# A change to a kernel

A Trainium2 kernel in raw Bass. Each change is traced through the code before it is run; then its result is given, and at the end why.

## The inputs

From the reference program:

~~~python
kernel_name = 'mk_flamingo_gated_d2_seqx_r8_7586e9'
~~~

The reference program's inputs, by name, type and shape:

~~~text
x: float32 [64, 64, 256]
ctx_512: float32 [64, 64, 64]
g_xattn: float32 [2]
g_ffn: float32 [2]
L0_ffn_gate_w: float32 [1024, 256]
L0_ffn_gate_b: float32 [1024]
L0_ffn_val_w: float32 [1024, 256]
L0_ffn_val_b: float32 [1024]
L0_ffn_out_w: float32 [256, 1024]
L0_ffn_out_b: float32 [256]
L1_xattn_Wq: float32 [2048, 256]
L1_xattn_w_kc_q: float32 [16, 128, 192]
L1_xattn_w_kc_kv: float32 [16, 128, 64]
L1_xattn_W_qr: float32 [16, 192, 64]
L1_xattn_W_kr: float32 [16, 64, 64]
L1_xattn_Wo: float32 [256, 2048]
L1_ffn_gate_w: float32 [8, 256]
L1_ffn_gate_b: float32 [8]
L1_ffn_bias: float32 [8]
L1_ffn_w1: float32 [8, 176, 256]
L1_ffn_b1: float32 [8, 176]
L1_ffn_w2: float32 [8, 256, 176]
L1_ffn_b2: float32 [8, 256]
~~~

## The kernel

This version passes the check below. Parts that the changes do not touch are left out, as marked.

~~~python
from contextlib import ExitStack
import numpy as np
import concourse.bass as bass
from concourse import mybir
ALU = mybir.AluOpType
ACT = mybir.ActivationFunctionType
AX = mybir.AxisListType
F32 = mybir.dt.float32
F16 = mybir.dt.float16
BF16 = mybir.dt.bfloat16
P = 128
BATCH, SEQ, D = 64, 64, 256
TILES = BATCH * SEQ // P
CD = 64
EPS = 1e-5
HID = 1024
HEADS1 = 16
KD, CQ, RR = 128, 192, 64
PAIRS1 = HEADS1 // 2
EXPERTS, EH = 8, 176
EB = EXPERTS * EH // P
ROUND0 = 1536.0
MAGIC = float(2 ** 23 + 0x6600)
S_Q = 2.0 ** 6
S_X = 2.0 ** 8
S_K = 2.0 ** 4
S_A = 2.0 ** 8
S_L = 2.0 ** 6
S_P = 8.0
S_R = 2.0 ** 20
S_C = 2.0 ** 6
S_B = 2.0 ** 6
S_W1 = 2.0 ** 6
S_H = 2.0 ** 6
S_W2 = 2.0 ** 6
BIG = float(1.5 * 2 ** 23)
def tiles_loop(eng, depth, stages):
    def iteration(n, parity, static):
        for lag, stage in stages:
            t = n - lag
            if static and not 0 <= t < TILES:
                continue
            stage(t, (parity - lag) % 2, (not static) or t >= 2)
    first = depth + 2 + depth % 2
    for n in range(first):
        iteration(n, n % 2, True)
    with eng.Fori(first, TILES - 1, 2) as n:
        iteration(n, 0, False)
        iteration(n + 1, 1, False)
    for n in range(TILES, TILES + depth):
        iteration(n, n % 2, True)
def build(nc, d, out, last_phase=4):
    with ExitStack() as ctx:
        def sb(name, shape, dt=F32):
            return ctx.enter_context(nc.sbuf_tensor(name, shape, dt))
        def sem(name):
            return ctx.enter_context(nc.semaphore(name))
# ... lines 58 to 91 left out
        before = sb("before", [P, 8, 8])
        b2s = sb("b2s", [EXPERTS, D])
        sel3 = sb("sel3", [24, EB, P], BF16)
        ARENA = 17 * 1024 + 256
        arena = sb("arena", [P, ARENA])
        bank = [ctx.enter_context(nc.psum_tensor(f"bank{i}", [P, 512], F32)) for i in range(8)]
        class Arena:
            def __init__(self):
                self.at = 0
# ... lines 101 to 115 left out
            def __init__(self, ph, mem, scale):
                self.scale = scale
                self.base = ph * TILES
                self.stat, self.mv, self.ve, self.rs = (
                    mem.take([2, 6]), mem.take([2, 2]), mem.take([2, 1]), mem.take([2, 1]))
                self.out = mem.take([2, D])
        passed = sem("passed")
        def held(eng, s, value):
            eng.wait_ge(s, value)
            eng.sem_inc(passed, 1)
        def stats(v, ln, t, p):
            v.bn_stats(ln.stat[:, p, :], xs[:, t, :]).then_inc(ln.bn, 1)
            held(v, ln.bn, ln.base + t + 1)
            v.bn_aggr(ln.mv[:, p, :], ln.stat[:, p, :]).then_inc(ln.agg, 1)
            v.wait_ge(ln.agg, ln.base + t + 1)
            v.tensor_scalar(ln.ve[:, p, :], ln.mv[:, p, 1:2], EPS, ln.scale ** -2, ALU.add, ALU.mult).then_inc(ln.var, 1)
        def rstd(g, ln, t, p):
            g.wait_ge(ln.var, ln.base + t + 1)
            g.tensor_tensor(ln.rs[:, p, :], ln.ve[:, p, :], half[:, :], ALU.pow).then_inc(ln.rstd, 1)
        def normalise(v, ln, t, p):
            v.wait_ge(ln.rstd, ln.base + t + 1)
            dst, src = ln.out[:, p, :], xs[:, t, :]
            if ln is ln1:
                dst = dst.rearrange("n (g k i) -> n k g i", k=8, g=4)
                src = src.rearrange("n (k g i) -> n k g i", k=8, g=4)
            v.tensor_scalar(dst, src, ln.mv[:, p, 0:1], ln.rs[:, p, :], ALU.subtract, ALU.mult).then_inc(ln.xn, 1)
# ... lines 142 to 185 left out
        N_CONST = 16 * len(const_loads)
        N_X = 16 * 3
# ... lines 188 to 222 left out
        ln3 = Norm(2, m3, S_X)
# ... lines 224 to 248 left out
        D3 = 5
# ... lines 250 to 279 left out
        def _(sp):
# ... lines 281 to 293 left out
            def pair_weights(i, p, used):
                if used:
                    sp.wait_ge(m_be, i - 1)
                    sp.wait_ge(m_ae, i - 1)
                hs2 = bass.ts(i, 2)
                sp.dma_start(wq_in[:, p], d["Wq"][hs2].rearrange("h k i -> k h i")).then_inc(m_ld[p], 16)
                sp.dma_start(cq_in[:, p], d["Cq"][hs2].rearrange("h k q -> k h q")).then_inc(m_ld[p], 16)
                for h in range(2):
                    sp.dma_start(dq_in[:, p, h], d["Dq"][bass.ts(i, 2)][h].rearrange("(c q) r -> q c r", q=96)).then_inc(m_ld[p], 16)
                sp.dma_start(et_in[:, p], d["ET"][hs2].rearrange("h r i -> r h i")).then_inc(m_ld[p], 16)
                sp.dma_start(ckv_in[:, p], d["Ckv"][hs2].rearrange("h k i -> k h i")).then_inc(m_ld[p], 16)
                sp.dma_start(wo_in[:, p], d["WoT"][hs2].rearrange("h k o -> k h o")).then_inc(m_ld[p], 16)
# ... lines 306 to 312 left out
            if last_phase >= 3:
                sp.wait_ge(f_x, TILES)
                def context(t, p, used):
                    if used:
                        sp.wait_ge(l_k2, t - 1)
                        sp.wait_ge(l_k1, t - 1)
                    for r in range(2):
                        rows = slice(64 * r, 64 * r + 64)
                        src = d["ctxT"][:, bass.ts(t, 2), :]
                        src2 = d["ctxTs"][:, bass.ts(t, 2), :]
                        sp.dma_start(kin[rows, p, 0], src).then_inc(l_kin[p], 16)
                        sp.dma_start(kin[rows, p, 1], src2).then_inc(l_kin[p], 16)
# ... lines 325 to 331 left out
            else:
                def store(t, p, used):
                    sp.wait_ge(e_x, t + 1)
                    sp.dma_start(out[bass.ts(t, P), :], xs[:, t, :]).then_inc(e_out, 16)
                tiles_loop(sp, 0, [(0, store)])
            sp.wait_ge(e_out, 16 * TILES)
        @block.gpsimd
        def _(g):
# ... lines 340 to 348 left out
            def a_keys(t, p, used):
                if used:
                    g.wait_ge(a_s, 4 * t - 4)
                src = khT[:, bass.ts(t, 2), :]
                g.tensor_tensor(kA[:, p], src.unsqueeze(2).broadcast_to([P, 2, 8, SEQ]),
                                kvmask[:, :].unsqueeze(1).unsqueeze(3).broadcast_to([P, 2, 8, SEQ]), ALU.mult).then_inc(a_kx, 1)
                src = klT[:, bass.ts(t, 2), :]
                g.tensor_tensor(kB[:, p], src.unsqueeze(2).broadcast_to([P, 2, 8, SEQ]),
                                lomask[:, :, :].unsqueeze(3).broadcast_to([P, 2, 8, SEQ]), ALU.mult).then_inc(a_kb, 1)
            def a_values(t, p, used):
                if used:
                    held(g, a_pv, t - 1)
                g.tensor_tensor(vx[:, p].rearrange("t n (k i) -> t n k i", k=2)[:, :, :, 0:8],
                                ctx2[:, bass.ts(t, 2), :].rearrange("t b (n k i) -> t (b n) k i", n=4, k=2),
                                rowhalf[:, :].unsqueeze(1).unsqueeze(3).broadcast_to([P, 8, 2, 8]),
                                ALU.mult).then_inc(a_vx, 1)
# ... lines 365 to 367 left out
            if last_phase >= 3:
                g.wait_ge(f_x, TILES)
                def twice(x, n):
                    return x.unsqueeze(2).broadcast_to([P, 2, 2, n])
                def table(x, n):
                    return x.unsqueeze(1).broadcast_to([P, 2, 2, n])
# ... lines 374 to 409 left out
        def _(a):
# ... lines 411 to 414 left out
            for j in range(6):
# ... lines 416 to 420 left out
                else:
                    m = j - 4
                    dst = wow[:, 4 * m:4 * m + 4, :]
                a.activation(dst, src if j < 4 else src.rearrange("p (c i) -> p c i", c=4), ACT.Copy).then_inc(q_ev, 1)
            def pair_evac(i, p, used):
                for h in range(2):
                    a.wait_ge(m_y, 2 * i + h + 1)
                    a.activation(ysb[:, h, :, :], bank[0][0:96, :].rearrange("q (c i) -> q c i", c=2), ACT.Copy).then_inc(m_ye, 1)
                    a.wait_ge(m_z, 2 * i + h + 1)
                    a.activation(zsb[:, h, :], bank[1][0:RR, 0:D], ACT.Copy).then_inc(m_ze, 1)
                a.wait_ge(m_a, i + 1)
                a.activation(wA[:, 0, :, bass.ts(i, P)], bank[2][:, 0:2 * P].rearrange("p (c n) -> p c n", c=2),
                             ACT.Copy, scale=S_A).then_inc(m_ah, 1)
                a.wait_ge(m_b, i + 1)
                a.activation(wB[:, 0, i, :], bank[3][:, 0:D], ACT.Copy, scale=S_B).then_inc(m_bh, 1)
# ... lines 436 to 441 left out
            def a_nmax(t, p, used):
                a.wait_ge(a_mt, t + 1)
                if used:
                    held(a, a_s, 4 * t - 4)
                a.activation(qB[64:80, p].rearrange("p b g n -> p b (g n)"),
                             bank[3][0:16, 0:2 * P].unsqueeze(1).broadcast_to([16, 2, 2 * P]),
                             ACT.Copy, scale=-1.0 / (S_Q * S_K)).then_inc(a_nm, 1)
            def a_exps(t, p, used):
                if used:
                    held(a, a_pv, t - 1)
                for j in range(4):
                    a.wait_ge(a_s, 4 * t + j + 1)
                    a.activation(PT1[:, p, j], bank[4 + j % 2][:, :], ACT.Exp, scale=8.0 ** -0.5 / (S_Q * S_K)).then_inc(a_exp, 1)
            def a_qevac(t, p, used):
                a.wait_ge(a_qt, t + 1)
                if used:
                    held(a, a_s, 4 * t - 4)
                src = bank[0][0:64, :].rearrange("p (g b n) -> p g b n", g=4, b=2)
                a.activation(qA[0:64, p].rearrange("p b g n -> p g b n"), src, ACT.Copy).then_inc(a_qe, 1)
                a.wait_ge(a_qe, 2 * t + 1)
                a.activation(qB[0:64, p], qA[0:64, p], ACT.Copy).then_inc(a_qe, 1)
            tiles_loop(a, D1, [(3, a_nmax), (3, a_exps), (1, a_qevac)])
            if last_phase >= 2:
                a.wait_ge(a_x, TILES)
                def f_xevac(t, p, used):
                    a.wait_ge(f_tr, t + 1)
                    if used:
                        held(a, f_vp, 2 * t - 2)
                    a.activation(xqT[:, p], bank[0][:, 0:P].bitcast(F16).rearrange("p (c n) -> p c n", c=2),
                                 ACT.Copy, bias=-ROUND0).then_inc(f_xe, 1)
                def f_silu(t, p, used):
                    a.wait_ge(f_g, 2 * t + 2)
                    if used:
                        held(a, f_h, t - 1)
                    a.activation(sil[:, p], gate[:, p], ACT.Silu).then_inc(f_sil, 1)
                def f_hevac(t, p, used):
                    a.wait_ge(f_ht, t + 1)
                    if used:
                        held(a, f_o, t - 1)
                    a.activation(hqT[:, p], bank[5][:, :].bitcast(F16).rearrange("p (c n) -> p c n", c=8),
                                 ACT.Copy, bias=-ROUND0).then_inc(f_he, 1)
                tiles_loop(a, D2, [(3, f_hevac), (2, f_silu), (1, f_xevac)])
            if last_phase >= 3:
                a.wait_ge(f_x, TILES)
                def l_tevac(t, p, used):
                    a.wait_ge(l_tr, t + 1)
                    if used:
                        held(a, l_qa, 2 * t - 2)
                    a.activation(xT3[:, p, 0], bank[0][:, 0:2 * P].rearrange("p (c n) -> p c n", c=2), ACT.Copy).then_inc(l_te, 1)
                def l_qevac(j):
                    def f(t, p, used):
                        if used and j == 0:
                            held(a, l_s, 2 * t - 2)
                        a.wait_ge(l_qa, 2 * t + j + 1)
                        a.activation(qa[:, p, 0, 4 * j:4 * j + 4], bank[1][:, :].rearrange("p (c n) -> p c n", c=4),
                                     ACT.Copy, scale=S_L / (S_X * S_A)).then_inc(l_qe, 1)
                    return f
                def l_nmax(t, p, used):
                    a.wait_ge(l_mt, t + 1)
                    if used:
                        held(a, l_s, 2 * t - 2)
                    a.activation(nm3[:, p], bank[3][0:16, 0:P], ACT.Copy, scale=-1.0, bias=S_P * S_L * S_K).then_inc(l_nm, 1)
                def l_exps(b):
                    def f(t, p, used):
                        a.wait_ge(l_s, 2 * t + b + 1)
                        if used:
                            held(a, l_pl, 2 * t + b - 1)
                        elif t:
                            a.wait_ge(l_pl, 2 * t + b - 1)
                        a.activation(PTf[:, b], bank[4][:, :], ACT.Exp, scale=1.0 / (S_L * S_K)).then_inc(l_exp, 1)
                        if used and b == 0:
                            held(a, l_pv, 2 * t - 2)
                        a.wait_ge(l_exp, 2 * t + b + 1)
                        a.activation(PT3[:, p, 0, b], PTf[:, b], ACT.Copy).then_inc(l_ph, 1)
                    return f
                def l_revac(b):
                    def f(t, p, used):
                        a.wait_ge(l_rb, 2 * t + b + 1)
                        if used:
                            held(a, l_c, 2 * t + b - 1)
                        elif t:
                            a.wait_ge(l_c, 2 * t + b - 1)
                        a.activation(rb3[:, b], bank[6][:, :], ACT.Copy).then_inc(l_re, 1)
                    return f
                def l_chigh(b):
                    def f(t, p, used):
                        if used and b == 0:
                            held(a, l_o, t - 1)
                        a.wait_ge(l_c, 2 * t + b + 1)
                        a.activation(cT[:, p, 0, :, 64 * b:64 * b + 64], cf[:, p, b].rearrange("p (k n) -> p k n", k=8),
                                     ACT.Copy).then_inc(l_ch, 1)
                    return f
                tiles_loop(a, D3, [(2, l_qevac(0)), (3, l_nmax), (4, l_revac(0)), (3, l_exps(0)), (4, l_revac(1)),
                                   (1, l_tevac), (4, l_chigh(0)), (2, l_qevac(1)), (3, l_exps(1)), (4, l_chigh(1))])
            if last_phase >= 4:
                a.wait_ge(l_x, TILES)
                def e_tevac(t, p, used):
                    a.wait_ge(e_tr, t + 1)
                    if used:
                        held(a, e_h, 3 * t - 3)
                    a.activation(xT4[:, p, 0], bank[0][:, 0:2 * P].rearrange("p (c n) -> p c n", c=2), ACT.Copy).then_inc(e_te, 1)
                def e_tanh(t, p, used):
                    a.wait_ge(e_rk, t + 1)
                    if used:
                        held(a, e_cc, 6 * t - 11)
                    a.activation(th4[:, p], dif4[:, p], ACT.Tanh).then_inc(e_th, 1)
                def e_ctev(t, p, used):
                    a.wait_ge(e_ct, t + 1)
                    if used:
                        held(a, e_y, t - 1)
                    a.activation(cT16[:, p], bank[2][0:24, 0:P // 2].bitcast(BF16), ACT.Copy)
                    a.activation(cTf[:, p], bank[2][0:8, P:2 * P], ACT.Copy, scale=S_H * S_W2).then_inc(e_cte, 1)
                def e_silu(c):
                    def f(t, p, used):
                        j0, j1 = CHUNKS4[c]
                        if used and c == 0:
                            held(a, e_hf, 3 * t - 3)
                        a.wait_ge(e_h, 3 * t + c + 1)
                        for j in range(j0, j1):
                            last = a.activation(sh4[:, p, j * P:(j + 1) * P], bank[3 + (p + c) % 2][:, (j - j0) * P:(j - j0 + 1) * P],
                                                ACT.Silu, bias=b1c[:, j:j + 1], scale=1.0 / (S_X * S_W1))
                        last.then_inc(e_sl, 1)
                    return f
                tiles_loop(a, D4, [(2, e_tevac), (3, e_silu(0)), (3, e_ctev), (3, e_silu(1)), (3, e_silu(2)), (2, e_tanh)])
        @block.tensor
        def _(pe):
# ... lines 568 to 571 left out
            for j in range(6):
# ... lines 573 to 575 left out
                if j < 4:
                    k, m = j // 2, j % 2
                    pe.wait_ge(q_bf, k + 1)
                    for c in range(8):
                        last = pe.transpose(dst[:, c * P:(c + 1) * P], wqb[:, c * D + m * P:c * D + (m + 1) * P], idb[:, :])
                else:
                    m = j - 4
                    pe.wait_ge(q_bf, 3)
# ... lines 584 to 588 left out
            def pair_products(i, p, used):
                pe.wait_ge(m_ld[p], 56 * i + (112 - 56 * p))
                for h in range(2):
                    if used:
                        held(pe, m_ye, 2 * i + h)
                    elif i + h:
                        pe.wait_ge(m_ye, 2 * i + h)
                    for c in range(2):
# ... lines 597 to 604 left out
                if used:
                    held(pe, m_ae, i)
                elif i:
                    pe.wait_ge(m_ae, i)
                for h in range(2):
# ... lines 610 to 613 left out
                if used:
                    held(pe, m_be, i)
                elif i:
                    pe.wait_ge(m_be, i)
                for h in range(2):
# ... lines 619 to 627 left out
            def a_trans(t, p, used):
                held(pe, ln1.xn, ln1.base + t + 1)
                if used:
                    held(pe, a_qe, 2 * t)
                    held(pe, a_ql, t)
                elif t:
                    pe.wait_ge(a_qe, 2 * t)
                    pe.wait_ge(a_ql, t)
                q = ln1.out[:, p, :].rearrange("n (g c) -> n g c", g=4)
                for g in range(4):
                    last = pe.transpose(bank[0][0:64, g * P:(g + 1) * P], q[:, g], idf[:, :])
                last.then_inc(a_qt, 1)
            def a_pass1(t, p, used):
                held(pe, a_qe, 2 * t + 1)
                held(pe, a_kx, t + 1)
                for j in range(4):
                    b, gp = j // 2, j % 2
                    if used:
                        held(pe, a_mx, 4 * t + j - 1)
                    elif 4 * t + j >= 2:
                        pe.wait_ge(a_mx, 4 * t + j - 1)
                    pe.matmul(bank[1 + j % 2][:, :], qA[0:64, p, b, 2 * gp:2 * gp + 2, :].rearrange("p g n -> p (g n)"),
                              kA[0:64, p, b].rearrange("p k n -> p (k n)"), start=True, stop=True).then_inc(a_p1, 1)
            def a_maxT(t, p, used):
                held(pe, a_mx, 4 * t + 4)
                if used:
                    held(pe, a_nm, t)
                elif t:
                    pe.wait_ge(a_nm, t)
                for gp in range(2):
                    last = pe.transpose(bank[3][0:16, gp * P:(gp + 1) * P], mx1[:, p, gp, :], idf[:, :])
                last.then_inc(a_mt, 1)
# ... lines 660 to 678 left out
            def a_sums(t, p, used):
# ... lines 680 to 692 left out
                last.then_inc(a_pv, 1)
            tiles_loop(pe, D1, [(3, a_maxT), (4, a_sums), (3, a_scores), (2, a_pass1), (1, a_trans)])
            if last_phase >= 2:
                pe.wait_ge(a_x, TILES)
                def f_trans(t, p, used):
                    held(pe, f_xm, t + 1)
                    if used:
                        held(pe, f_xe, t)
                    elif t:
                        pe.wait_ge(f_xe, t)
                    q = xm[:, p, :].bitcast(F16).rearrange("p (n two) -> p n two", two=2)[:, :, 0]
                    dst = bank[0][:, 0:P].bitcast(F16)
                    for c in range(2):
                        last = pe.transpose(dst[:, c * P:(c + 1) * P], q[:, c * P:(c + 1) * P], id16[:, :])
                    last.then_inc(f_tr, 1)
                def f_prod(t, p, used):
                    held(pe, f_xe, t + 1)
                    for j in range(4):
                        done, made = (f_g, f_gp) if j < 2 else (f_v, f_vp)
                        if used:
                            held(pe, done, 2 * t)
                        elif t:
                            pe.wait_ge(done, 2 * t)
                        for c in range(2):
                            last = pe.matmul(bank[1 + j][:, :], xqT[:, p, c, :], wgv[:, c, j * 512:(j + 1) * 512],
                                             start=(c == 0), stop=(c == 1))
                        last.then_inc(made, 1)
                def f_htrans(t, p, used):
                    held(pe, f_hm, t + 1)
                    if used:
                        held(pe, f_he, t)
                    elif t:
                        pe.wait_ge(f_he, t)
                    q = hm[:, p, :].bitcast(F16).rearrange("p (n two) -> p n two", two=2)[:, :, 0]
                    dst = bank[5][:, :].bitcast(F16)
                    for c in range(8):
                        last = pe.transpose(dst[:, c * P:(c + 1) * P], q[:, c * P:(c + 1) * P], id16[:, :])
                    last.then_inc(f_ht, 1)
                def f_outp(t, p, used):
                    held(pe, f_he, t + 1)
                    if used:
                        held(pe, f_y, t)
                    elif t:
                        pe.wait_ge(f_y, t)
                    for c in range(8):
                        last = pe.matmul(bank[6][:, 0:D], hqT[:, p, c, :], wow[:, c, :], start=(c == 0), stop=(c == 7))
                    last.then_inc(f_o, 1)
                tiles_loop(pe, D2, [(4, f_outp), (3, f_htrans), (2, f_prod), (1, f_trans)])
            if last_phase >= 3:
                pe.wait_ge(f_x, TILES)
                def l_trans(t, p, used):
                    held(pe, ln3.xn, ln3.base + t + 1)
                    if used:
                        held(pe, l_te, t)
                        held(pe, l_tl, t)
                    elif t:
                        pe.wait_ge(l_te, t)
                        pe.wait_ge(l_tl, t)
                    for c in range(2):
                        last = pe.transpose(bank[0][:, c * P:(c + 1) * P], ln3.out[:, p, c * P:(c + 1) * P], idf[:, :])
                    last.then_inc(l_tr, 1)
                def l_query(j):
                    def f(t, p, used):
                        if j == 0:
                            held(pe, l_te, t + 1)
                            held(pe, l_tl, t + 1)
                        for done in (l_qe, l_ql):
                            if used:
                                held(pe, done, 2 * t + j)
                            elif 2 * t + j:
                                pe.wait_ge(done, 2 * t + j)
                        for k in range(4):
                            pair = 4 * j + k
                            for n, (wp, xp, c) in enumerate((wp, xp, c) for wp, xp in ((0, 0), (0, 1), (1, 0)) for c in range(2)):
                                last = pe.matmul(bank[1][:, k * P:(k + 1) * P], wA[:, wp, c, pair * P:(pair + 1) * P],
                                                 xT3[:, p, xp, c, :], start=(n == 0), stop=(n == 5))
                        last.then_inc(l_qa, 1)
                    return f
                def l_pass1(j):
                    def f(t, p, used):
                        held(pe, l_qe, 2 * t + j + 1)
                        if j == 0:
                            held(pe, l_kb, 2 * t + 1)
                        if used:
                            held(pe, l_mx, 2 * t + j)
                        elif 2 * t + j:
                            pe.wait_ge(l_mx, 2 * t + j)
                        for b in range(2):
                            for k in range(4):
                                last = pe.matmul(bank[2][64 * b:64 * b + 64, k * P:(k + 1) * P],
                                                 qa[:, p, 0, 4 * j + k, 64 * b:64 * b + 64], kbd[:, p, 0, b], start=True, stop=True)
                        last.then_inc(l_p1, 1)
                    return f
                def l_maxT(t, p, used):
                    held(pe, l_mx, 2 * t + 2)
                    for done in (l_nm, l_rc):
                        if used:
                            held(pe, done, t)
                        elif t:
                            pe.wait_ge(done, t)
                    pe.transpose(bank[3][0:16, 0:P], mx3[:, p], idf[:, :]).then_inc(l_mt, 1)
                def l_scores(b):
                    def f(t, p, used):
                        if b == 0:
                            held(pe, l_nm, t + 1)
                            held(pe, l_kb, 2 * t + 2)
                            held(pe, l_ql, 2 * t + 2)
                        if used:
                            held(pe, l_exp, 2 * t + b)
                        elif 2 * t + b:
                            pe.wait_ge(l_exp, 2 * t + b)
                        dst = bank[4][:, :].rearrange("p (k n) -> p k n", k=8)
                        for n, (kp, qp) in enumerate(((0, 0), (0, 1), (1, 0))):
                            pe.matmul(dst, kbd[:, p, kp, b], qa[:, p, qp, :, 64 * b:64 * b + 64], start=(n == 0), stop=False)
                        for k in range(PAIRS1):
                            last = pe.matmul(bank[4][:, 64 * k:64 * k + 64], sel1[:, k, :], nm3[:, p, 64 * b:64 * b + 64],
                                             start=False, stop=(k == PAIRS1 - 1))
                        last.then_inc(l_s, 1)
                    return f
                def l_sums(t, p, used):
                    held(pe, l_ph, 2 * t + 2)
                    held(pe, l_pl, 2 * t + 2)
                    for b in range(2):
                        for n, (k, pp) in enumerate((k, pp) for k in range(PAIRS1) for pp in range(2)):
                            last = pe.matmul(bank[3][0:16, P + 64 * b:P + 64 * b + 64], cnt[:, k, :], PT3[:, p, pp, b, 64 * k:64 * k + 64],
                                             start=(n == 0), stop=(n == 2 * PAIRS1 - 1))
                    last.then_inc(l_sum, 1)
                def l_recips(b):
                    def f(t, p, used):
                        if b == 0:
                            held(pe, l_rh, t + 1)
                            held(pe, l_rl, t + 1)
                        if used:
                            held(pe, l_re, 2 * t + b)
                        elif 2 * t + b:
                            pe.wait_ge(l_re, 2 * t + b)
                        for k in range(PAIRS1):
                            last = pe.matmul(bank[6][:, 64 * k:64 * k + 64], selr[:, k, :], rr3[:, p, 64 * b:64 * b + 64],
                                             start=True, stop=True)
                        last.then_inc(l_rb, 1)
                    return f
                def l_weighted(b):
                    def f(t, p, used):
                        if b == 0:
                            held(pe, l_vb, 2 * t + 2)
                        if used:
                            held(pe, l_c, 2 * t + b)
                        elif 2 * t + b:
                            pe.wait_ge(l_c, 2 * t + b)
                        for n, (vp, pp) in enumerate(((0, 0), (0, 1), (1, 0))):
                            last = pe.matmul(bank[5][:, :], vbd[:, p, vp, b], PT3[:, p, pp, b], start=(n == 0), stop=(n == 2))
                        last.then_inc(l_pv, 1)
                    return f
                def l_outp(part):
                    def f(t, p, used):
                        if part == 0:
                            held(pe, l_ch, 2 * t + 2)
                            held(pe, l_cl, 2 * t + 2)
                            if used:
                                held(pe, l_x, t)
                            elif t:
                                pe.wait_ge(l_x, t)
                        for k in range(4 * part, 4 * part + 4):
                            for n, (cp, wp) in enumerate(((0, 0), (0, 1), (1, 0))):
                                last = pe.matmul(bank[7][:, 0:D], cT[:, p, cp, k, :], wB[:, wp, k, :],
                                                 start=(k == 0 and n == 0), stop=(k == PAIRS1 - 1 and n == 2))
                        if part == 1:
                            last.then_inc(l_o, 1)
                    return f
                tiles_loop(pe, D3, [(2, l_query(0)), (4, l_sums), (3, l_maxT), (5, l_outp(0)), (5, l_outp(1)),
                                    (4, l_recips(0)), (3, l_scores(0)), (2, l_pass1(0)), (4, l_weighted(0)),
                                    (4, l_recips(1)), (1, l_trans), (2, l_query(1)), (4, l_weighted(1)),
                                    (3, l_scores(1)), (2, l_pass1(1))])
            if last_phase >= 4:
                pe.wait_ge(l_x, TILES)
                def e_trans(t, p, used):
                    held(pe, ln4.xn, ln4.base + t + 1)
                    for done in (e_te, e_tl):
                        if used:
                            held(pe, done, t)
                        elif t:
                            pe.wait_ge(done, t)
                    for c in range(2):
                        last = pe.transpose(bank[0][:, c * P:(c + 1) * P], ln4.out[:, p, c * P:(c + 1) * P], idf[:, :])
                    last.then_inc(e_tr, 1)
                def e_score(t, p, used):
                    held(pe, e_te, t + 1)
                    held(pe, e_tl, t + 1)
                    if used:
                        held(pe, e_s1, t)
                    elif t:
                        pe.wait_ge(e_s1, t)
                    for n, (xp, wp, c) in enumerate((xp, wp, c) for xp, wp in ((0, 0), (0, 1), (1, 0)) for c in range(2)):
                        last = pe.matmul(bank[1][:, 0:8], xT4[:, p, xp, c, :], gw16[:, wp, c, :], start=(n == 0), stop=(n == 5))
                    last.then_inc(e_sc, 1)
                def e_combT(t, p, used):
                    held(pe, e_cc, 6 * t + 6)
                    if used:
                        held(pe, e_cte, t)
                    elif t:
                        pe.wait_ge(e_cte, t)
                    pe.transpose(bank[2][0:24, 0:P // 2].bitcast(BF16), cpart[:, p], idb[:, :])
                    pe.transpose(bank[2][0:8, P:2 * P], comb[:, p], idf[:, :]).then_inc(e_ct, 1)
                def e_hid(c):
                    def f(t, p, used):
                        j0, j1 = CHUNKS4[c]
                        if used:
                            held(pe, e_sl, 3 * t + c - 1)
                        elif 3 * t + c >= 2:
                            pe.wait_ge(e_sl, 3 * t + c - 1)
                        for j in range(j0, j1):
                            for n, (wp, xp, k) in enumerate((wp, xp, k) for wp, xp in ((0, 0), (0, 1), (1, 0)) for k in range(2)):
                                last = pe.matmul(bank[3 + (p + c) % 2][:, (j - j0) * P:(j - j0 + 1) * P], w1T[:, wp, k, j * P:(j + 1) * P],
                                                 xT4[:, p, xp, k, :], start=(n == 0), stop=(n == 5))
                        last.then_inc(e_h, 1)
                    return f
                def e_spread(c):
                    def f(t, p, used):
                        j0, j1 = CHUNKS4[c]
                        if c == 0:
                            held(pe, e_cte, t + 1)
                        if used:
                            held(pe, e_hf, 3 * t + c - 1)
                        elif 3 * t + c >= 2:
                            pe.wait_ge(e_hf, 3 * t + c - 1)
                        for j in range(j0, j1):
                            last = pe.matmul(bank[5 + (p + c) % 2][:, (j - j0) * P:(j - j0 + 1) * P], sel3[:, j, :], cT16[:, p],
                                             start=True, stop=True)
                        last.then_inc(e_cb2, 1)
                    return f
                def e_outp(t, p, used):
                    held(pe, e_hs, t + 1)
                    if used:
                        held(pe, e_x, t)
                    elif t:
                        pe.wait_ge(e_x, t)
                    for n, (j, hp, wp) in enumerate((j, hp, wp) for j in range(EB) for hp, wp in ((0, 0), (0, 1), (1, 0))):
                        pe.matmul(bank[7][:, 0:D], hs[:, p, hp, j * P:(j + 1) * P], w2T[:, wp, j, :], start=(n == 0), stop=False)
                    pe.matmul(bank[7][:, 0:D], cTf[:, p], b2s[:, :], start=False, stop=True).then_inc(e_y, 1)
                tiles_loop(pe, D4, [(2, e_trans), (3, e_hid(0)), (3, e_hid(1)), (3, e_combT), (3, e_spread(0)), (3, e_spread(1)), (2, e_score),
                                    (3, e_hid(2)), (3, e_spread(2)), (4, e_outp)])
        @block.vector
        def _(v):
# ... lines 936 to 967 left out
            def pair_evac(i, p, used):
                v.wait_ge(m_ah, i + 1)
                v.scalar_tensor_tensor(wA[:, 1, :, bass.ts(i, P)], bank[2][:, 0:2 * P].rearrange("p (c n) -> p c n", c=2),
                                       S_A, wA[:, 0, :, bass.ts(i, P)], ALU.mult, ALU.subtract).then_inc(m_ae, 1)
                v.wait_ge(m_bh, i + 1)
                v.scalar_tensor_tensor(wB[:, 1, i, :], bank[3][:, 0:D], S_B, wB[:, 0, i, :], ALU.mult, ALU.subtract).then_inc(m_be, 1)
# ... lines 974 to 984 left out
            v.wait_ge(w_lo, 2)
            def norm_of(ln, guard):
                def f(t, p, used):
                    if used:
                        guard(t)
                    normalise(v, ln, t, p)
                return f
            def a_max(t, p, used):
                if used:
                    held(v, a_mt, t - 1)
                for j in range(4):
                    b, gp = j // 2, j % 2
                    v.wait_ge(a_p1, 4 * t + j + 1)
                    v.tensor_reduce(mx1[:, p, gp, 8 * b:8 * b + 8], bank[1 + j % 2][:, :].rearrange("p (k n) -> p k n", k=8),
                                    AX.X, ALU.max).then_inc(a_mx, 1)
            def a_qlow(t, p, used):
                v.wait_ge(a_qe, 2 * t + 1)
                if used:
                    held(v, a_s, 4 * t - 4)
                v.tensor_tensor(qA[64:128, p].rearrange("p b g n -> p g b n"),
                                bank[0][0:64, :].rearrange("p (g b n) -> p g b n", g=4, b=2),
                                qA[0:64, p].rearrange("p b g n -> p g b n"), ALU.subtract).then_inc(a_ql, 1)
            def a_final(t, p, used):
                o = bank[6][:, 0:288].rearrange("p (h i) -> p h i", h=32)
                v.wait_ge(a_pv, t + 1)
                v.reciprocal(rec1[:, p], o[:, :, 8:9]).then_inc(a_rec, 1)
                v.wait_ge(a_rec, t + 1)
                v.tensor_tensor(att1[:, p], o[:, :, 0:8], rec1[:, p].broadcast_to([P, 32, 8]), ALU.mult).then_inc(a_att, 1)
                v.wait_ge(a_att, t + 1)
                v.scalar_tensor_tensor(xs[:, t, :], att1[:, p].rearrange("p h i -> p (h i)"), gT[:, 0:1], xs[:, t, :],
                                       ALU.mult, ALU.add).then_inc(a_x, 1)
            tiles_loop(v, D1, [(4, a_final), (0, lambda t, p, u: stats(v, ln1, t, p)),
                               (1, norm_of(ln1, lambda t: held(v, a_qt, t - 1))), (2, a_max), (1, a_qlow)])
            if last_phase >= 2:
                v.wait_ge(a_x, TILES)
                v.wait_ge(q_ev, 6)
                def f_quant(t, p, used):
                    v.wait_ge(ln2.xn, ln2.base + t + 1)
                    v.tensor_reduce(gx[:, p, 0:1], ln2.out[:, p, :], AX.X, ALU.max, apply_absolute_value=True).then_inc(f_ab, 1)
                    v.wait_ge(f_ab, t + 1)
                    v.tensor_scalar(gx[:, p, 1:2], gx[:, p, 0:1], 1e-5, 1.0 / 127.0, ALU.max, ALU.mult).then_inc(f_c1, 1)
                    v.wait_ge(f_c1, t + 1)
                    v.reciprocal(gx[:, p, 2:3], gx[:, p, 1:2]).then_inc(f_c2, 1)
                    v.tensor_scalar(sg[:, p, :], gam[:, 0:2], gx[:, p, 1:2], None, ALU.mult).then_inc(f_sc, 1)
                    v.wait_ge(f_c2, t + 1)
                    if used:
                        held(v, f_tr, t - 1)
                    v.tensor_scalar(xm[:, p, :], ln2.out[:, p, :], gx[:, p, 2:3], MAGIC, ALU.mult, ALU.add).then_inc(f_xm, 1)
                def f_gv(t, p, used):
                    if used:
                        held(v, f_sil, t - 1)
                    v.wait_ge(f_sc, t + 1)
                    for k, (made, done, dst) in enumerate(((f_gp, f_g, gate), (f_vp, f_v, val))):
                        for j in range(2):
                            v.wait_ge(made, 2 * t + j + 1)
                            v.scalar_tensor_tensor(dst[:, p, j * 512:(j + 1) * 512], bank[1 + 2 * k + j][:, :], sg[:, p, k:k + 1],
                                                   bgv[:, k, j * 512:(j + 1) * 512], ALU.mult, ALU.add).then_inc(done, 1)
                def f_hidden(t, p, used):
                    v.wait_ge(f_sil, t + 1)
# ... lines 1044 to 1056 left out
                def f_final(t, p, used):
                    v.wait_ge(f_o, t + 1)
                    v.scalar_tensor_tensor(yb[:, p], bank[6][:, 0:D], gh[:, p, 3:4], bo[:, :], ALU.mult, ALU.add).then_inc(f_y, 1)
                    v.wait_ge(f_y, t + 1)
                    v.scalar_tensor_tensor(xs[:, t, :], yb[:, p], gT[:, 2:3], xs[:, t, :], ALU.mult, ALU.add).then_inc(f_x, 1)
                tiles_loop(v, D2, [(4, f_final), (2, f_gv), (0, lambda t, p, u: stats(v, ln2, t, p)),
                                   (1, norm_of(ln2, lambda t: None)), (1, f_quant), (2, f_hidden)])
            if last_phase >= 3:
                v.wait_ge(f_x, TILES)
                v.wait_ge(g_done, 4)
                for p in range(2):
                    v.memset(rr3[:, p], 0.0).then_inc(l_z, 1)
                v.wait_ge(l_z, 2)
                def l_max(j):
                    def f(t, p, used):
                        if used and j == 0:
                            held(v, l_mt, t - 1)
                        v.wait_ge(l_p1, 2 * t + j + 1)
                        v.tensor_reduce(mx3[:, p, 8 * j:8 * j + 8], bank[2][:, :].rearrange("p (k n) -> p k n", k=8),
                                        AX.X, ALU.max).then_inc(l_mx, 1)
                    return f
                def l_tlow(t, p, used):
                    v.wait_ge(l_te, t + 1)
                    v.tensor_tensor(xT3[:, p, 1], bank[0][:, 0:2 * P].rearrange("p (c n) -> p c n", c=2), xT3[:, p, 0],
                                    ALU.subtract).then_inc(l_tl, 1)
                def l_qlow(j):
                    def f(t, p, used):
                        v.wait_ge(l_qe, 2 * t + j + 1)
                        v.scalar_tensor_tensor(qa[:, p, 1, 4 * j:4 * j + 4].rearrange("p k n -> p (k n)"), bank[1][:, :],
                                               S_L / (S_X * S_A), qa[:, p, 0, 4 * j:4 * j + 4].rearrange("p k n -> p (k n)"),
                                               ALU.mult, ALU.subtract).then_inc(l_ql, 1)
                    return f
                def l_plow(b):
                    def f(t, p, used):
                        v.wait_ge(l_ph, 2 * t + b + 1)
                        v.tensor_tensor(PT3[:, p, 1, b], PTf[:, b], PT3[:, p, 0, b], ALU.subtract).then_inc(l_pl, 1)
                    return f
                def l_rsum(t, p, used):
                    v.wait_ge(l_sum, t + 1)
                    v.reciprocal(rs3[:, p], bank[3][0:16, P:2 * P]).then_inc(l_rc, 1)
                    v.wait_ge(l_rc, t + 1)
                    if used:
                        held(v, l_rb, 2 * t - 2)
                    v.tensor_scalar(rr3[0:16, p], rs3[:, p], S_R, None, ALU.mult).then_inc(l_rh, 1)
                    v.wait_ge(l_rh, t + 1)
                    v.scalar_tensor_tensor(rr3[32:48, p], rs3[:, p], S_R, rr3[0:16, p], ALU.mult, ALU.subtract).then_inc(l_rl, 1)
                def l_context(b):
                    def f(t, p, used):
                        v.wait_ge(l_re, 2 * t + b + 1)
                        v.wait_ge(l_pv, 2 * t + b + 1)
                        v.scalar_tensor_tensor(cf[:, p, b], bank[5][:, :], S_C / (S_R * S_K), rb3[:, b],
                                               ALU.mult, ALU.mult).then_inc(l_c, 1)
                    return f
                def l_clow(b):
                    def f(t, p, used):
                        v.wait_ge(l_ch, 2 * t + b + 1)
                        half_b = slice(64 * b, 64 * b + 64)
                        v.tensor_tensor(cT[:, p, 1, :, half_b], cf[:, p, b].rearrange("p (k n) -> p k n", k=8),
                                        cT[:, p, 0, :, half_b], ALU.subtract).then_inc(l_cl, 1)
                    return f
                def l_final(t, p, used):
                    v.wait_ge(l_o, t + 1)
                    v.scalar_tensor_tensor(xs[:, t, :], bank[7][:, 0:D], g3s[:, 0:1], xs[:, t, :], ALU.mult, ALU.add).then_inc(l_x, 1)
                tiles_loop(v, D3, [(2, l_qlow(0)), (0, lambda t, p, u: stats(v, ln3, t, p)),
                                   (1, norm_of(ln3, lambda t: held(v, l_tr, t - 1))), (4, l_rsum), (5, l_final),
                                   (3, l_plow(0)), (2, l_max(0)), (4, l_context(0)), (1, l_tlow), (4, l_clow(0)),
                                   (2, l_qlow(1)), (4, l_context(1)), (2, l_max(1)), (3, l_plow(1)), (4, l_clow(1))])
            if last_phase >= 4:
                v.wait_ge(l_x, TILES)
                def e_route(t, p, used):
                    v.wait_ge(e_sc, t + 1)
                    v.scalar_tensor_tensor(sc4[:, p], bank[1][:, 0:8], 1.0 / (S_X * S_W1), gb8[:, 0, :], ALU.mult, ALU.add).then_inc(e_s1, 1)
                    v.wait_ge(e_s1, t + 1)
                    sj = sc4[:, p].unsqueeze(1).broadcast_to([P, 8, 8])
                    se = sc4[:, p].unsqueeze(2).broadcast_to([P, 8, 8])
                    v.tensor_tensor(gt[:, p], sj, se, ALU.is_gt).then_inc(e_rt, 1)
                    v.tensor_tensor(eq[:, p], sj, se, ALU.is_equal).then_inc(e_rt, 1)
                    v.wait_ge(e_rt, 7 * t + 2)
                    v.tensor_tensor(eq[:, p], eq[:, p], before[:, :, :], ALU.mult).then_inc(e_rt, 1)
                    v.wait_ge(e_rt, 7 * t + 3)
                    v.tensor_tensor(gt[:, p], gt[:, p], eq[:, p], ALU.add).then_inc(e_rt, 1)
                    v.wait_ge(e_rt, 7 * t + 4)
                    v.tensor_reduce(rank[:, p], gt[:, p], AX.X, ALU.add).then_inc(e_rt, 1)
                    v.wait_ge(e_rt, 7 * t + 5)
                    v.tensor_scalar(half4[:, p], rank[:, p], 1.5, 0.5, ALU.is_lt, ALU.mult).then_inc(e_rt, 1)
                    v.wait_ge(e_rt, 7 * t + 6)
                    v.tensor_tensor(es4[:, p], half4[:, p], sc4[:, p], ALU.mult).then_inc(e_rt, 1)
                    v.wait_ge(e_rt, 7 * t + 7)
                    v.tensor_reduce(mid4[:, p], es4[:, p], AX.X, ALU.add).then_inc(e_md, 1)
                    v.wait_ge(e_md, t + 1)
# ... lines 1147 to 1164 left out
                def e_tlow(t, p, used):
                    v.wait_ge(e_te, t + 1)
                    v.tensor_tensor(xT4[:, p, 1], bank[0][:, 0:2 * P].rearrange("p (c n) -> p c n", c=2), xT4[:, p, 0],
                                    ALU.subtract).then_inc(e_tl, 1)
                def e_scale(c):
                    def f(t, p, used):
                        j0, j1 = CHUNKS4[c]
                        v.wait_ge(e_sl, 3 * t + c + 1)
                        v.wait_ge(e_cb2, 3 * t + c + 1)
                        v.scalar_tensor_tensor(hf[:, p, j0 * P:j1 * P], sh4[:, p, j0 * P:j1 * P], S_H, bank[5 + (p + c) % 2][:, 0:(j1 - j0) * P],
                                               ALU.mult, ALU.mult).then_inc(e_hf, 1)
                    return f
                def e_split(t, p, used):
                    v.wait_ge(e_hf, 3 * t + 3)
                    if used:
                        held(v, e_y, t - 1)
                    v.tensor_copy(hs[:, p, 0], hf[:, p]).then_inc(e_hh, 1)
                    v.wait_ge(e_hh, t + 1)
                    v.tensor_tensor(hs[:, p, 1], hf[:, p], hs[:, p, 0], ALU.subtract).then_inc(e_hs, 1)
                def e_final(t, p, used):
                    v.wait_ge(e_y, t + 1)
                    v.scalar_tensor_tensor(xs[:, t, :], bank[7][:, 0:D], g3s[:, 1:2], xs[:, t, :], ALU.mult, ALU.add).then_inc(e_x, 1)
                tiles_loop(v, D4, [(5, e_final), (3, e_comb), (0, lambda t, p, u: stats(v, ln4, t, p)),
                                   (1, norm_of(ln4, lambda t: held(v, e_tr, t - 1))), (2, e_tlow), (3, e_scale(0)), (3, e_scale(1)),
                                   (2, e_route), (3, e_scale(2)), (3, e_split)])
def constants():
# ... lines 1191 to 1207 left out
    c["sel3"] = np.tile((unit[None, :] == np.arange(8)[:, None]).astype(np.float32).reshape(8, EB, P), (3, 1, 1))
# ... lines 1209 to 1220 left out
    def diagonal(a):
        return (S_K * np.kron(np.eye(2, dtype=f), a)).reshape(P, 2, 64).astype(f)
# ... lines 1223 to 1226 left out
def kernel(x, ctx_512, g_xattn, g_ffn, L0_ffn_gate_w, L0_ffn_gate_b, L0_ffn_val_w, L0_ffn_val_b, L0_ffn_out_w,
# ... lines 1228 to 1253 left out
    d = {k[3:]: nc.dram_tensor(k, v.shape, mybir.dt.from_np(v.dtype), kind="ExternalInput").ap()
         for k, v in arrays.items()}
    out = nc.dram_tensor("out", (BATCH * SEQ, D), F32, kind="ExternalOutput").ap()
# ... lines 1257 to 1259 left out
LAST_PHASE = 4
~~~

## The check

Each version is built for the chip and then run in the instruction-level simulator with its race detector on. The run must end, and the outputs must be finite and agree with the reference within bounds. A version can fail by a data race, a semaphore race, a deadlock, NaN or inf, wrong values, a read of memory that it has not written, or a refusal by the build. The simulator fills memory that was never written with NaN and refuses most reads of bytes that still belong to an earlier tile. The race detector takes semaphore waits and drains, with what follows from them, as order. Queue order serves between TensorE's matmuls and transposes, except in the row-tile case below; on another engine it does not order a compute instruction's write after an earlier compute instruction's read, whatever the distance. It also counts as data races, when nothing orders them, two engines on one PSUM bank and 32-partition quadrant, reads included; two matmuls from different row tiles of one tiling mode into one bank and quadrant; and two Pool instructions in which different Q7 cores both read or both write the same 16 partitions, the cores being counted from each operand's start partition. A wait on an engine's compute instruction covers its earlier compute instructions. Most reads of SBUF or PSUM bytes last written under another tensor's name are refused, padding included.

## Change 1, to the kernel above

~~~diff
--- before.py
+++ after.py
@@ -531,7 +531,7 @@
                         a.activation(cT[:, p, 0, :, 64 * b:64 * b + 64], cf[:, p, b].rearrange("p (k n) -> p k n", k=8),
                                      ACT.Copy).then_inc(l_ch, 1)
                     return f
-                tiles_loop(a, D3, [(2, l_qevac(0)), (3, l_nmax), (4, l_revac(0)), (3, l_exps(0)), (4, l_revac(1)),
+                tiles_loop(a, D3, [(2, l_qevac(0)), (3, l_nmax), (3, l_exps(0)), (4, l_revac(0)), (4, l_revac(1)),
                                    (1, l_tevac), (4, l_chigh(0)), (2, l_qevac(1)), (3, l_exps(1)), (4, l_chigh(1))])
             if last_phase >= 4:
                 a.wait_ge(l_x, TILES)
@@ -812,6 +812,10 @@
                 def l_sums(t, p, used):
                     held(pe, l_ph, 2 * t + 2)
                     held(pe, l_pl, 2 * t + 2)
+                    if used and not isinstance(t, int):
+                        held(pe, l_nm, t + 2)
+                    else:
+                        pe.wait_ge(l_nm, min(t + 2, TILES))
                     for b in range(2):
                         for n, (k, pp) in enumerate((k, pp) for k in range(PAIRS1) for pp in range(2)):
                             last = pe.matmul(bank[3][0:16, P + 64 * b:P + 64 * b + 64], cnt[:, k, :], PT3[:, p, pp, b, 64 * k:64 * k + 64],
@@ -859,9 +863,9 @@
                         if part == 1:
                             last.then_inc(l_o, 1)
                     return f
-                tiles_loop(pe, D3, [(2, l_query(0)), (4, l_sums), (3, l_maxT), (5, l_outp(0)), (5, l_outp(1)),
-                                    (4, l_recips(0)), (3, l_scores(0)), (2, l_pass1(0)), (4, l_weighted(0)),
-                                    (4, l_recips(1)), (1, l_trans), (2, l_query(1)), (4, l_weighted(1)),
+                tiles_loop(pe, D3, [(2, l_query(0)), (3, l_maxT), (4, l_sums), (5, l_outp(0)), (3, l_scores(0)), (2, l_pass1(0)),
+                                    (5, l_outp(1)), (4, l_recips(0)), (4, l_weighted(0)), (4, l_recips(1)),
+                                    (1, l_trans), (2, l_query(1)), (4, l_weighted(1)),
                                     (3, l_scores(1)), (2, l_pass1(1))])
             if last_phase >= 4:
                 pe.wait_ge(l_x, TILES)
@@ -1117,9 +1121,9 @@
                 def l_final(t, p, used):
                     v.wait_ge(l_o, t + 1)
                     v.scalar_tensor_tensor(xs[:, t, :], bank[7][:, 0:D], g3s[:, 0:1], xs[:, t, :], ALU.mult, ALU.add).then_inc(l_x, 1)
-                tiles_loop(v, D3, [(2, l_qlow(0)), (0, lambda t, p, u: stats(v, ln3, t, p)),
-                                   (1, norm_of(ln3, lambda t: held(v, l_tr, t - 1))), (4, l_rsum), (5, l_final),
-                                   (3, l_plow(0)), (2, l_max(0)), (4, l_context(0)), (1, l_tlow), (4, l_clow(0)),
+                tiles_loop(v, D3, [(2, l_qlow(0)), (4, l_rsum), (0, lambda t, p, u: stats(v, ln3, t, p)),
+                                   (1, norm_of(ln3, lambda t: held(v, l_tr, t - 1))), (2, l_max(0)), (3, l_plow(0)),
+                                   (5, l_final), (4, l_context(0)), (1, l_tlow), (4, l_clow(0)),
                                    (2, l_qlow(1)), (4, l_context(1)), (2, l_max(1)), (3, l_plow(1)), (4, l_clow(1))])
             if last_phase >= 4:
                 v.wait_ge(l_x, TILES)
~~~

### Trace

1. The diff, hunk by hunk.
 - ACT list: `(3, l_exps(0))` moves ahead of `(4, l_revac(0))`; touches bank 4, bank 6, PTf, PT3, rb3, l_exp, l_ph, l_re.
 - `l_sums`: a new wait on l_nm, value t + 2, capped at TILES = 32 in static trips; concerns bank 3.
 - PE list: `(3, l_maxT)` now precedes `(4, l_sums)`; `l_scores(0)` and `l_pass1(0)` move up between `l_outp(0)` and `l_outp(1)`; banks 2, 3, 4, 7.
 - Vector list: `l_rsum` moves to second place, `l_max(0)` before `l_plow(0)`, `l_final` later; bank 3, rs3, rr3, mx3, xs, semaphores l_rc, l_rh, l_rl, l_mx, l_pl, l_x.

2. Trip structure. D3 = 5, so `first = depth + 2 + depth % 2` gives 8. Static trips are n = 0..7, the Fori runs n = 8..31 in pairs, and static trips n = 32..36 close. A stage of lag L handles t = n - L. In static trips `used` is t >= 2; in the Fori it is always true.

3. ACT hunk. At n = 3 ACT runs l_qevac(0)(1), l_nmax(0), l_exps(0)(0), then l_tevac(2), l_qevac(1)(1), l_exps(1)(0). Does l_exps(0)(0) wait for anything behind it? It needs l_s >= 1, from l_scores(0)(0), whose `held(pe, l_nm, t + 1)` or its first-trip form needs l_nm >= 1, issued just ahead on ACT. The l_revac stages have lag 4 and do not exist before n = 4. At n = 4, l_exps(0)(1) has t = 1 and waits l_pl >= 1, from l_plow(0)(0) of trip 3 on the vector engine. The move alone therefore leaves no wait on a later ACT instruction in these trips.

4. The new wait in `l_sums`. At n = 4, t = 0: `pe.wait_ge(l_nm, min(t + 2, TILES))` asks for l_nm >= 2. The second l_nm increment is l_nmax(1), ACT at n = 4, which waits `a.wait_ge(l_mt, t + 1)`, that is l_mt >= 2, from l_maxT(1) on PE at n = 4. With l_maxT now ahead of l_sums the wait itself points to an earlier PE instruction. In the middle, n = 20: l_sums(16) asks for 18, and l_nmax(17) gives 18. Last, n = 35: l_sums(31) asks min(33, 32) = 32, the final count. The values are reachable provided l_maxT issues. The intent is plain: l_nmax reads bank 3 partitions 0..15 on ACT while l_sums writes the same bank and quadrant, and the PSUM page of the Trainium skill counts that as a collision.

5. PE hunk, l_maxT ahead of l_sums. The body of l_maxT is unchanged:
 `for done in (l_nm, l_rc):` with `held(pe, done, t)` or `pe.wait_ge(done, t)`.
 At n = 3, t = 0: neither branch fires, as t = 0 and `used` is false; only `held(pe, l_mx, 2 * t + 2)`, l_mx >= 2, met by l_max(0)(0) and l_max(1)(0) of trip 2.
 At n = 4, t = 1: `elif t` fires, so PE waits l_mx >= 4, l_nm >= 1 and l_rc >= 1. The l_mx count of 4 comes from l_max(0)(1) and l_max(1)(1) of trip 3; l_nm >= 1 from l_nmax(0) of trip 3. Who supplies l_rc >= 1?

6. The l_rc supplier. `v.reciprocal(rs3[:, p], bank[3][0:16, P:2 * P]).then_inc(l_rc, 1)` in l_rsum, preceded by `v.wait_ge(l_sum, t + 1)`. For t = 0 that is l_sum >= 1. The l_sum increment is `last.then_inc(l_sum, 1)` at the end of l_sums, here l_sums(0), PE at n = 4. In the changed list l_sums(0) stands after l_maxT(1) on the PE queue. So l_maxT(1) waits for l_rc 1, which waits for l_sum 1, which is behind l_maxT(1) in PE program order. In the old list l_sums(0) stood ahead and the chain resolved.

7. Can anything break this cycle? Is there another l_rc increment? In the printed code only l_rsum increments it, and l_rsum's own `v.wait_ge(l_rc, t + 1)` fits exactly one increment per tile. The omitted stages l_keys and l_values are Pool stages; no printed line gives them a hand in l_rc. Could PE pass over a blocked wait? The tensor page of the Trainium skill lets only LDWEIGHTS be pulled ahead of in-flight matmuls, with MATMULs in program order; a semaphore wait in PE's stream is not passed by l_sums' matmuls.

8. Does execution reach n = 4 on PE? Trip 3 needs checking with the reordered lists. PE: l_query(0)(1), l_maxT(0), l_scores(0)(0), l_pass1(0)(1), l_trans(2), l_query(1)(1), l_scores(1)(0), l_pass1(1)(1). l_pass1(0)(1) needs l_qe >= 3 (l_qevac(0)(1), first on ACT) and l_mx >= 2. Vector then runs l_max(0)(1) on l_p1 >= 3, l_plow(0)(0) on l_ph >= 1, l_tlow(2), l_qlow(1)(1), l_max(1)(1), l_plow(1)(0). l_scores(1)(0) needs l_exp >= 1, given by l_exps(0)(0). l_pass1(1)(1) needs l_mx >= 3, from l_max(0)(1), which is earlier on vector. Trip 3 drains. At n = 4 l_query(0)(2) needs l_te and l_tl >= 3 and l_qe, l_ql >= 4, all from trip 3. PE then stops at l_maxT(1).

9. State at the stop: PE holds on l_rc >= 1; vector, after l_qlow(0)(2), holds in l_rsum(0) on l_sum >= 1; ACT, after l_qevac(0)(2), holds in l_nmax(1) on l_mt >= 2. All three are mutually blocked, whatever the timing.

10. Earlier faults in trips 0..3? l_sums, l_rsum, l_revac, l_outp and l_final have not run, so bank 3 has only l_maxT(0) written and l_nmax(0) reading, ordered by l_mt. Banks 2 and 4 have single writers and readers ordered by l_p1/l_mx and l_s/l_exp; l_max(0) and l_plow(0) touch disjoint tensors. No operand shape changed. No earlier fault appears.

11. Weighing. The cycle l_maxT(1) → l_rc → l_rsum(0) → l_sum → l_sums(0), behind l_maxT(1) on PE, is certain on every schedule and arises in the first trip where both stages exist. The forecast is a deadlock in phase 3 at n = 4.

Verdict before the run: it deadlocks (chance of passing: 2 in 100).

### Result

The version deadlocked.

~~~text
DeadlockException: Deadlock detected!
simulate(): machine quiescent with 16 timeline(s) still parked — deadlock:
  core 0 I-1215: parked on SemWait { wait: SyncWait { sync_type: semaphore, id: 197, ant_name: Some("l_mt"), wait_mode: sem_ge_imm, wait_value: Some(2), wait_reg: None }, receive_overhead_ns: 8 }
  core 0 I-211: parked on SemWait { wait: SyncWait { sync_type: semaphore, id: 188, ant_name: Some("l_k2"), wait_mode: sem_ge_reg, wait_value: None, wait_reg: Some("SP_SP_tiles_loop_fori_191_i_snap_194") }, receive_overhead_ns: 0 }
  core 0 I-3631: parked on SemWait { wait: SyncWait { sync_type: semaphore, id: 205, ant_name: Some("l_rc"), wait_mode: sem_ge_imm, wait_value: Some(1), wait_reg: None }, receive_overhead_ns: 29 }
  core 0 I-478: parked on SemWait { wait: SyncWait { sync_type: semaphore, id: 102, ant_name: Some("ln_var"), wait_mode: sem_ge_imm, wait_value: Some(69), wait_reg: None }, receive_overhead_ns: 35 }
  core 0 I-8220: parked on SemWait { wait: SyncWait { sync_type: semaphore, id: 204, ant_name: Some("l_sum"), wait_mode: sem_ge_imm, wait_value: Some(1), wait_reg: None }, receive_overhead_ns: 7 }
[cut]
~~~

## Trying a fix

Steps 5 and 6 found this fault: I-3631 (`l_rc`, 1) is `l_maxT(1)`, I-8220 (`l_sum`, 1) `l_rsum(0)`, I-1215 (`l_mt`, 2) `l_nmax(1)`; the message is cut. Moved first, `l_maxT(t)` must count only the reciprocals through tile t - 2.

~~~diff
--- before.py
+++ after.py
@@ -786,9 +786,9 @@
                 def l_maxT(t, p, used):
                     held(pe, l_mx, 2 * t + 2)
-                    for done in (l_nm, l_rc):
-                        if used:
-                            held(pe, done, t)
-                        elif t:
-                            pe.wait_ge(done, t)
+                    if used:
+                        held(pe, l_nm, t)
+                        held(pe, l_rc, t - 1)
+                    elif t:
+                        pe.wait_ge(l_nm, t)
                     pe.transpose(bank[3][0:16, 0:P], mx3[:, p], idf[:, :]).then_inc(l_mt, 1)
                 def l_scores(b):
~~~

`l_maxT(t)` now needs `l_rc` at t - 1, from `l_rsum(t - 2)` a trip earlier. The new `l_nm` wait keeps `l_sums(t - 1)`, and so its reciprocal, behind `l_nmax(t)` on bank 3. For `l_sums(31)`, with no later `l_maxT`, the `l_pl` wait covers `l_rsum(30)`. Walking the other reordered stages shows no further cycle or lost guard. The left-out Pool stages, likely unaffected, are the remaining risk. Chance of passing: 88 in 100.

The patched version passed the check.

The run confirms that waiting on `l_rc` at t - 1 ends the deadlock with no race shown; the patched version was not run on a chip. It cures the fault and gives up no part of the change. The cause's "must count only" is too strong: `l_mx` at 2t + 2 already covers `l_rsum(t - 2)`, so `l_rc` could go. The forecast's word on the left-out Pool stages was a guess.

## Why change 1 failed

A wait can be met only if its supplier does not itself need something behind that wait on the same queue. Before the change, `l_sums(t - 1)` stood ahead of `l_maxT(t)`, so the `l_rc` guard at t resolved and also kept `l_nmax(t)` behind that reciprocal on bank 3.

A chip would hang too: the wait values come from the code, and MATMULs keep program order.

The trace in hindsight. Steps 5 and 6 decided it, and the message shows the waits of step 9. One wording slips. In step 3, "or its first-trip form" has no counterpart: `l_scores(0)` holds on l_nm t + 1 in every trip, and the value 1 is right. Step 4 left its finding open on whether l_maxT issues, and steps 5 to 7 followed that up. The result bears out step 8 on where PE stops. Step 7 leaned on left-out Pool stages, under names that no printed line gives, not raising l_rc; the parked wait bears that out. The new l_nm wait in `l_sums` stands unchanged in the patched version, which passed, so it was no second fault.

To carry over. When a stage is moved ahead of another on one engine's queue, follow every wait in the moved stage through the other engines, with the numbers of the first trip in which the wait fires, to see whether its supplier, or anything that the supplier needs, now sits behind it.
